# A change to a kernel

A Trainium2 kernel in Tile for eight cores. Each change is traced through the code before it is run; then its result is given, and at the end why.

## The inputs

From the reference program:

~~~python
kernel_name = 'mk_seq_preln_d1_jaxref_r4_4bebd8'
~~~

The reference program's inputs, by name, type and shape, before any split over the cores:

~~~text
L0_attn_x: bfloat16 [4, 2048, 256]
L0_attn_Wq: bfloat16 [256, 128]
L0_attn_bq: bfloat16 [128]
L0_attn_Wk: bfloat16 [256, 128]
L0_attn_bk: bfloat16 [128]
L0_attn_Wv: bfloat16 [256, 128]
L0_attn_bv: bfloat16 [128]
L0_attn_Wa: bfloat16 [256, 1]
L0_attn_ba: bfloat16 [1]
L0_attn_Wb: bfloat16 [256, 1]
L0_attn_bb: bfloat16 [1]
L0_attn_Wg: bfloat16 [256, 128]
L0_attn_bg: bfloat16 [128]
L0_attn_Wo: bfloat16 [128, 256]
L0_attn_bo: bfloat16 [256]
L0_ffn_gamma_x: bfloat16 [256]
L0_ffn_gamma_slot: bfloat16 [256]
L0_ffn_slot_embeds: bfloat16 [8, 128, 256]
L0_ffn_w1: bfloat16 [256, 1024]
L0_ffn_w2: bfloat16 [1024, 256]
~~~

## The kernel

This version passes the check below.

~~~python
import numpy as np
import ml_dtypes
import concourse.bass as bass
import concourse.tile as tile
from concourse import mybir
from concourse.libnrt import PhysicalAddress, get_dma_mask_from_physical, logical_to_physical_core_id
F32 = mybir.dt.float32
BF = mybir.dt.bfloat16
ACT = mybir.ActivationFunctionType
ALU = mybir.AluOpType
AX = mybir.AxisListType
PIECES = [[0], [1], [2], [3], [4], [5], [6], [7]]
RG = [list(range(8))]
HEAD = 78.0
ZMIN = 1e-33
CORES = ("core_a", "core_b", "hbm")
def input_shard_spec():
    return {
        "L0_attn_x": (("core_a", "core_b"), "hbm", None),
        "L0_ffn_slot_embeds": (CORES, None, None),
    }
def _constants():
    i = np.arange(128)
    ident = (i[:, None] == i[None, :]).astype(np.float32)
    ms = []
    for l in range(6):
        m = 1 << l
        bs, bt = i[:, None] // m, i[None, :] // m
        ms.append(-((bs % 2 == 0) & (bt == bs + 1)).astype(np.float32))
    return np.concatenate([ident] + ms, axis=1).astype(ml_dtypes.bfloat16)
def kernel(tc: tile.TileContext, ins: dict, outs: list) -> None:
    nc = tc.nc
    out = outs[0]
    P = 128
    NT = 8
    x = ins["L0_attn_x"]
    W = {k: ins["L0_attn_W" + k] for k in "qkvabgo"}
    b_ = {k: ins["L0_attn_b" + k] for k in "qkvabgo"}
    cst = nc.inline_tensor(_constants(), name="cst")
    odd = nc.inline_tensor(
        np.tile((np.arange(8) % 2).astype(np.float32)[:, None], (1, 128)), name="oddcore"
    )
    with tc.sbuf_pool(name="sb", bufs=1) as sb:
        ps_cm = tc.psum_pool(name="ps", bufs=1)
        ps, n1, n2 = ps_cm.__enter__(), 4, 2
        def one():
            return ps.tile([P, 512], F32, name="one", tag="one", bufs=n1)
        def oneb():
            return ps.tile([P, 1024], BF, name="oneb", tag="one", bufs=n1)
        def two():
            return ps.tile([P, 1024], F32, name="two", tag="two", bufs=n2)
        def twob():
            return ps.tile([P, 2048], BF, name="twob", tag="two", bufs=n2)
        v4 = lambda p_: p_[:, 0:512].rearrange("p (j t) -> p j t", t=P)
        G = [slice(0, 4), slice(4, 8)]
        xs = sb.tile([P, NT, 256], BF, name="xs")
        xr = x.rearrange("a (j p) d -> p (a j) d", p=P)
        for g in range(4):
            eng = nc.sync if g % 2 == 0 else nc.scalar
            eng.dma_start(out=xs[:, 2 * g:2 * g + 2, :], in_=xr[:, 2 * g:2 * g + 2, :])
        consts = sb.tile([P, 7, P], BF, name="consts")
        cr = cst[:, :].rearrange("p (l t) -> p l t", l=7)
        wq = sb.tile([P, 2, P], BF, name="wq")
        wg = sb.tile([P, 2, P], BF, name="wg")
        wkv = sb.tile([P, 2, 256], BF, name="wkv")
        wab = sb.tile([P, 2, 2], BF, name="wab")
        wo = sb.tile([P, 256], BF, name="wo")
        se = sb.tile([P, 256], BF, name="se")
        w1 = sb.tile([P, 2, 1024], BF, name="w1")
        w2 = sb.tile([P, 8, 256], BF, name="w2")
        bkv = sb.tile([1, 256], BF, name="bkv")
        bo = sb.tile([1, 256], BF, name="bo")
        bob = sb.tile([P, 256], BF, name="bob")
        bcb = sb.tile([P, 4], BF, name="bcb")
        gam = sb.tile([P, 2, 2], BF, name="gam")
        hodd = sb.tile([P, 1], F32, name="hodd")
        row = lambda h: h.rearrange("(a n) -> a n", a=1)
        wr = lambda k: W[k].rearrange("(k p) c -> p k c", p=P)
        nc.sync.dma_start(out=consts[:, 0, :], in_=cr[:, 0, :])
        nc.sync.dma_start(out=wab[:, :, 0:1], in_=wr("a"))
        nc.sync.dma_start(out=wkv[:, :, 0:128], in_=wr("k"))
        nc.scalar.dma_start(out=wab[:, :, 1:2], in_=wr("b"))
        nc.sync.dma_start(out=wkv[:, :, 128:256], in_=wr("v"))
        nc.gpsimd.dma_start(out=bcb[:, 2:3], in_=row(b_["a"]).to_broadcast([P, 1]))
        nc.gpsimd.dma_start(out=bkv[0:1, 0:128], in_=row(b_["k"]))
        nc.gpsimd.dma_start(out=bkv[0:1, 128:256], in_=row(b_["v"]))
        nc.gpsimd.dma_start(out=bcb[:, 3:4], in_=row(b_["b"]).to_broadcast([P, 1]))
        nc.gpsimd.dma_start(out=bcb[:, 0:1], in_=b_["q"].rearrange("(p n) -> p n", n=1))
        nc.gpsimd.dma_start(out=bcb[:, 1:2], in_=b_["g"].rearrange("(p n) -> p n", n=1))
        nc.sync.dma_start(out=wq[:], in_=wr("q"))
        nc.sync.dma_start(out=wg[:], in_=wr("g"))
        nc.sync.dma_start(out=se[:], in_=ins["L0_ffn_slot_embeds"].rearrange("a p d -> (a p) d"))
        nc.sync.dma_start(out=consts[:, 1:7, :], in_=cr[:, 1:7, :])
        nc.sync.dma_start(out=gam[:, 0, :], in_=ins["L0_ffn_gamma_x"].rearrange("(k p) -> p k", p=P))
        nc.sync.dma_start(out=gam[:, 1, :], in_=ins["L0_ffn_gamma_slot"].rearrange("(k p) -> p k", p=P))
        nc.sync.dma_start(out=wo[:], in_=W["o"][:, :])
        nc.sync.dma_start(out=bo[:], in_=row(b_["o"]))
        nc.sync.dma_start(out=bob[:], in_=row(b_["o"]).to_broadcast([P, 256]))
        nc.sync.dma_start(out=w1[:], in_=ins["L0_ffn_w1"].rearrange("(k p) h -> p k h", p=P))
        nc.sync.dma_start(out=w2[:], in_=ins["L0_ffn_w2"].rearrange("(k p) h -> p k h", p=P))
        ident = consts[:, 0, :]
        at_cm = tc.sbuf_pool(name="at", bufs=1)
        at = at_cm.__enter__()
        ones = sb.tile([1, P], BF, name="ones")
        nc.vector.memset(ones[:], 1.0)
        mhalf = sb.tile([P, NT], F32, name="mhalf")
        nc.vector.memset(mhalf[:], -0.5)
        warm = sb.tile([P, 512], BF, name="warm")
        nc.vector.memset(warm[:], 0.0)
        def heat(n):
            pw = one()
            for _ in range(n):
                nc.tensor.matmul(pw[:], warm[:, 0:P], warm[:], start=True, stop=True)
        Xs = [None] + [at.tile([P, NT, P], BF, name=f"X{l}") for l in range(1, 7)]
        for l in range(1, 6):
            nc.vector.memset(Xs[l][:].bitcast(F32), 0.0)
        pin = tc.keep_in_program_order
        order = tc.manual_schedule(
            engines={mybir.EngineType.PE, mybir.EngineType.DVE, mybir.EngineType.Activation, mybir.EngineType.Pool})
        order.__enter__()
        pid = nc.partition_id()
        heat(19)
        def rpow(o, i, c, op):
            nc.gpsimd.tensor_scalar(o, i, c, None, op)
            nc.gpsimd.tensor_tensor(o, o, mhalf[:, 0:o.shape[1]], ALU.pow)
        ia = at.tile([P, NT, P], BF, name="ia")
        nc.scalar.copy(out=ia[:], in_=ident.unsqueeze(1).to_broadcast([P, NT, P]))
        nc.scalar.preload_act_table_set("sigmoid_and_others")
        st = at.tile([P, NT, 6], F32, name="st1")
        mv = at.tile([P, NT, 2], F32, name="mv1")
        rstd = at.tile([P, NT], F32, name="rstd1")
        nmr = at.tile([P, NT], F32, name="nmr1")
        xn = at.tile([P, NT, 256], BF, name="xn")
        xnT = at.tile([P, 2, NT, P], BF, name="xnT")
        bc = sb.tile([P, 4], F32, name="bc")
        for g in range(2):
            sl = G[g]
            for j in range(4 * g, 4 * g + 4):
                nc.vector.bn_stats(out=st[:, j, :], in_=xs[:, j, :])
            for j in range(4 * g, 4 * g + 4):
                nc.vector.bn_aggr(out=mv[:, j, :], in_=st[:, j, :])
            rpow(rstd[:, sl], mv[:, sl, 1], 1e-5, ALU.add)
        ptx = [[None, None], [None, None]]
        pkv = []
        def kv_bias():
            for g in range(2):
                pkv.append(two()[:].rearrange("p (c j t) -> p c j t", c=2, t=P))
                for c in range(2):
                    nc.tensor.matmul(pkv[g][:, c], ones[:], bkv[:, c * P:(c + 1) * P].unsqueeze(1).to_broadcast([1, 4, P]),
                                     start=True, stop=False)
        def xnt(g, k):
            e = nc.vector.tensor_copy if k == 0 else nc.scalar.copy
            e(out=xnT[:, k, G[g], :], in_=v4(ptx[g][k]))
        for g in range(2):
            sl = G[g]
            nc.vector.scalar_tensor_tensor(nmr[:, sl], mv[:, sl, 0], -1.0, rstd[:, sl], ALU.mult, ALU.mult)
            for j in range(4 * g, 4 * g + 4):
                if j % 4 != 1:
                    if j == 7:
                        xnt(0, 0)
                    nc.vector.tensor_scalar(xn[:, j, :], xs[:, j, :], mv[:, j, 0:1], rstd[:, j:j + 1],
                                            ALU.subtract, ALU.mult)
                else:
                    nc.scalar.activation(xn[:, j, :], xs[:, j, :], ACT.Identity, bias=nmr[:, j:j + 1], scale=rstd[:, j:j + 1])
            for k in range(2):
                ptx[g][k] = oneb()
                for j in range(4 * g, 4 * g + 4):
                    nc.tensor.transpose(ptx[g][k][:, (j % 4) * P:(j % 4 + 1) * P], xn[:, j, k * P:(k + 1) * P], ident)
            if g == 0:
                kv_bias()
                heat(2)
        xnt(0, 1)
        xnt(1, 0)
        xnt(1, 1)
        nc.vector.tensor_copy(out=bc[:], in_=bcb[:])
        qT = at.tile([P, NT, P], BF, name="qT")
        gT = at.tile([P, NT, P], BF, name="gT")
        arow = at.tile([P, NT, P], F32, name="arow")
        brw = at.tile([P, NT, P], BF, name="brw")
        bcol = at.tile([P, NT], F32, name="bcol")
        a0b = at.tile([1, NT], BF, name="a0b")
        D = at.tile([P, NT, P], BF, name="D")
        Db = at.tile([P, NT, P], BF, name="Db")
        kn = at.tile([P, NT, P], BF, name="kn")
        bv_bk = at.tile([P, NT, 256], BF, name="bvbk")
        kss = at.tile([P, NT], F32, name="kss")
        kri = at.tile([P, NT], F32, name="kri")
        kjunk = at.tile([P, P], BF, name="kjunk")
        qg = at.tile([P, NT, P], BF, name="qg")
        nbg = at.tile([P, NT], F32, name="nbg")
        gC = at.tile([P, NT], F32, name="gC")
        dcol = at.tile([P, NT], F32, name="dcol")
        dk = at.tile([P, NT, P], BF, name="dk")
        gI = at.tile([P, NT, P], BF, name="gI")
        knT = at.tile([P, NT, P], BF, name="knT")
        B = at.tile([P, NT, P], BF, name="B")
        Bl = [at.tile([P, NT, P], BF, name=f"B{l}") for l in range(6)]
        T = at.tile([P, NT, P], BF, name="T")
        R = at.tile([P, NT, P], BF, name="R")
        wm = at.tile([P, 2], F32, name="wm")
        sej = at.tile([P, 256], F32, name="sej")
        xsc = at.tile([P, NT, 256], BF, name="xsc")
        woc = at.tile([P, 256], BF, name="woc")
        seT = sb.tile([P, 2, P], BF, name="seT")
        ssq = at.tile([P, 2], F32, name="ssq")
        sen = at.tile([P, 256], BF, name="sen")
        gcol = at.tile([P, 2], F32, name="gcol")
        gxc = sb.tile([P, 2], F32, name="gxc")
        SL = at.tile([P, 2, 5, P], BF, name="SL")
        MN = at.tile([P, 2, 5, 2, P], BF, name="MN")
        bc4 = lambda c, sl: c[:, sl].unsqueeze(2).to_broadcast([P, 4, P])
        fl = lambda t: t.rearrange("p j t -> p (j t)")
        mk = lambda l: consts[:, 1 + l, :].unsqueeze(1).to_broadcast([P, 4, P])
        def proj(g, kind):
            pp = one()
            for k in range(2):
                if kind in "ab":
                    lhs = wab[:, k, "ab".index(kind):"ab".index(kind) + 1].to_broadcast([P, P])
                else:
                    lhs = (wq if kind == "q" else wg)[:, k, :]
                nc.tensor.matmul(pp[:], lhs, xnT[:, k, G[g], :], start=(k == 0), stop=(k == 1))
            return pp
        def alpha(g):
            sl = G[g]
            pa = proj(g, "a")
            nc.scalar.activation(arow[:, sl, :], v4(pa), ACT.Sigmoid, bias=bc[:, 2:3])
            nc.vector.tensor_copy(out=a0b[0:1, sl], in_=arow[0:1, sl, 0])
            nc.vector.memset(arow[:, sl, 0:1], 0.0)
            nc.vector.tensor_tensor_scan(fl(D[:, sl, :]), fl(arow[:, sl, :]), fl(ia[:, sl, :]), 0.0, ALU.mult, ALU.add)
        def kv(g, c):
            cs = slice(c * P, (c + 1) * P)
            for j in range(4 * g, 4 * g + 4):
                for k in range(2):
                    nc.tensor.matmul(pkv[g][:, c, j % 4, :], xnT[:, k, j, :], wkv[:, k, cs], start=False, stop=(k == 1 and j % 4 == 3))
        def norms(g):
            for j in range(4 * g, 4 * g + 4):
                nc.scalar.activation(kjunk[:], pkv[g][:, 0, j % 4, :], ACT.Square, accum_out=kss[:, j:j + 1])
            rpow(kri[:, G[g]], kss[:, G[g]], 1e-24, ALU.max)
        def keys(g):
            nc.vector.tensor_mul(kn[:, G[g], :], pkv[g][:, 0], bc4(kri, G[g]))
            pt = oneb()
            for j in range(4 * g, 4 * g + 4):
                nc.tensor.transpose(pt[:, (j % 4) * P:(j % 4 + 1) * P], kn[:, j, :], ident)
            return pt
        def keys_t(g, pt):
            nc.vector.tensor_copy(out=knT[:, G[g], :], in_=v4(pt))
            pb2 = one()
            for j in range(4 * g, 4 * g + 4):
                nc.tensor.matmul(pb2[:, (j % 4) * P:(j % 4 + 1) * P], knT[:, j, :], knT[:, j, :], start=True, stop=True)
            return pb2
        def beta(g):
            pb = proj(g, "b")
            nc.scalar.activation(brw[:, G[g], :], v4(pb), ACT.Sigmoid, bias=bc[:, 3:4])
        def gram(g, pb2):
            nc.vector.tensor_mul(B[:, G[g], :], v4(pb2), Db[:, G[g], :])
            nc.vector.tensor_mul(Bl[0][:, G[g], :], B[:, G[g], :], mk(0))
        def level0(g):
            pt = one()
            nc.tensor.matmul(pt[:], ident, ia[:, G[g], :], start=True, stop=False)
            for j in range(4 * g, 4 * g + 4):
                nc.tensor.matmul(pt[:, (j % 4) * P:(j % 4 + 1) * P], Bl[0][:, j, :], ident, start=False, stop=(j % 4 == 3))
            nc.scalar.copy(out=T[:, G[g], :], in_=v4(pt))
        def level0_r(g):
            sl = G[g]
            nc.vector.tensor_mul(Bl[1][:, sl, :], B[:, sl, :], mk(1))
            nc.vector.tensor_add(R[:, sl, :], ia[:, sl, :], Bl[0][:, sl, :])
        def beta_v(js):
            for j in js:
                nc.scalar.activation(bv_bk[:, j, 0:P], pkv[j // 4][:, 1, j % 4, :], ACT.Copy, scale=bcol[:, j:j + 1])
        alpha(0)
        alpha(1)
        kv(0, 0)
        kv(1, 0)
        norms(0)
        norms(1)
        beta(0)
        beta(1)
        kv(0, 1)
        kv(1, 1)
        pz = one()
        for j in range(NT):
            for k in range(2):
                nc.tensor.matmul(pz[:, j:j + 1], xnT[:, k, j, :], wab[:, k, 1:2], start=(k == 0), stop=(k == 1))
        heat(1)
        nc.vector.tensor_copy(out=dcol[:], in_=D[:, :, P - 1])
        t0 = keys(0)
        heat(1)
        nc.vector.tensor_mul(Db[:, G[0], :], D[:, G[0], :], brw[:, G[0], :])
        p0 = keys_t(0, t0)
        heat(2)
        t1 = keys(1)
        nc.scalar.activation(bcol[:], pz[:, 0:NT], ACT.Sigmoid, bias=bc[:, 3:4])
        beta_v(range(0, 6))
        gram(0, p0)
        heat(1)
        level0(0)
        beta_v(range(6, 8))
        nc.vector.tensor_mul(Db[:, G[1], :], D[:, G[1], :], brw[:, G[1], :])
        p1 = keys_t(1, t1)
        heat(2)
        level0_r(0)
        gram(1, p1)
        level0_r(1)
        for l in range(3, 6):
            for g in range(2):
                nc.gpsimd.tensor_mul(Bl[l][:, G[g], :], B[:, G[g], :], mk(l))
        for g in range(2):
            nc.gpsimd.tensor_mul(dk[:, G[g], :], kn[:, G[g], :], bc4(dcol, G[g]))
        for g in range(2):
            nc.vector.tensor_mul(Bl[2][:, G[g], :], B[:, G[g], :], mk(2))
        pg, pgv = [], []
        def gamma_col():
            pc = one()
            for j in range(NT):
                nc.tensor.matmul(pc[:, j:j + 1], D[0:1, j, :], a0b[0:1, j:j + 1], start=True, stop=True)
            nc.vector.scalar_tensor_tensor(nbg[:], pc[:, 0:NT], -1.0, bcol[:], ALU.mult, ALU.mult)
        def gamma_row(g):
            if g == 0:
                pg.append(two())
                pgv.append(pg[0][:].rearrange("p (j t) -> p j t", t=P))
            for j in range(4 * g, 4 * g + 4):
                nc.tensor.matmul(pg[0][:, j * P:(j + 1) * P], a0b[0:1, j:j + 1].to_broadcast([1, P]), D[0:1, j, :], start=True, stop=True)
            if g == 1:
                nc.vector.tensor_copy(out=gC[:], in_=pgv[0][:, :, P - 1])
        def bk(js):
            for j in js:
                nc.vector.tensor_scalar(bv_bk[:, j, P:256], kn[:, j, :], nbg[:, j:j + 1], None, ALU.mult)
        pqg = {}
        def qg_mm(kind, g, ks=(0, 1)):
            if g == 0 and 0 in ks:
                pqg[kind] = two()
            for k in ks:
                nc.tensor.matmul(pqg[kind][:, 512 * g:512 * g + 512], (wq if kind == "q" else wg)[:, k, :], xnT[:, k, G[g], :],
                                 start=(k == 0), stop=(k == 1))
        def q_out(h):
            nc.scalar.activation(qT[:, 2 * h:2 * h + 2, :], pqg["q"][:, 256 * h:256 * h + 256].rearrange("p (j t) -> p j t", t=P),
                                 ACT.Identity, bias=bc[:, 0:1])
        def g_out(g):
            return nc.scalar.activation(gT[:, G[g], :], v4(pqg["g"][:, 512 * g:512 * g + 512]), ACT.Sigmoid, bias=bc[:, 1:2])
        def q_gamma(g):
            return nc.vector.tensor_mul(qg[:, G[g], :], qT[:, G[g], :], pgv[0][:, G[g], :])
        heat1 = lambda: heat(1)
        def embed_norm():
            nc.scalar.activation(sej[:], se[:], ACT.Square, accum_out=ssq[:, 0:1])
            rpow(ssq[:, 1:2], ssq[:, 0:1], 1e-24, ALU.max)
        def slot_embeds():
            nc.vector.tensor_scalar(sen[:], se[:], ssq[:, 1:2], None, ALU.mult)
            nc.vector.tensor_copy(out=gxc[:], in_=gam[:, 0, :])
            nc.vector.scalar_tensor_tensor(gcol[:], gam[:, 0, :], 16.0, gam[:, 1, :], ALU.mult, ALU.mult)
            pt = oneb()
            for k in range(2):
                nc.tensor.transpose(pt[:, k * P:(k + 1) * P], sen[:, k * P:(k + 1) * P], ident)
            for k in range(2):
                nc.vector.tensor_scalar(seT[:, k, :], pt[:, k * P:(k + 1) * P], gcol[:, k:k + 1], None, ALU.mult)
        def centre(which):
            src, dst = (wo, woc) if which == 0 else (bob, bob)
            nc.scalar.activation(sej[:], src[:], ACT.Copy, scale=-1.0 / 256, accum_out=wm[:, which:which + 1])
            e = nc.gpsimd if which == 0 else nc.vector
            e.tensor_scalar(dst[:], src[:], wm[:, which:which + 1], None, ALU.add)
        def centred(js):
            for j in js:
                nc.vector.scalar_tensor_tensor(xsc[:, j, :], xs[:, j, :], mv[:, j, 0:1], bob[:], ALU.subtract, ALU.add)
        def state_init():
            for g in range(2):
                nc.gpsimd.tensor_mul(gI[:, G[g], :], ia[:, G[g], :], bc4(gC, G[g]))
            nc.gpsimd.memset(SL[:, :, 0, :], 0.0)
            for h in range(2):
                nc.gpsimd.tensor_copy(out=MN[:, h, 0, :, :], in_=ia[:, 0:2, :])
            nc.gpsimd.dma_start(out=hodd[:], in_=odd[bass.ds(pid, 1), :].rearrange("a p -> p a"))
        side = {
            1: ([gamma_col], [lambda: gamma_row(0), lambda: centred((5, 6))]),
            2: ([lambda: gamma_row(1), embed_norm], [state_init, lambda: bk(range(0, 4))]),
            3: ([lambda: qg_mm("q", 0, (0,)), lambda: centre(0)], [lambda: qg_mm("q", 0, (1,)), lambda: bk(range(4, 8)), lambda: centred((7, 0, 1))]),
            4: ([lambda: q_out(0), lambda: qg_mm("q", 1, (0,))], [lambda: qg_mm("q", 1, (1,)), slot_embeds, lambda: centred((2, 3))]),
            5: ([lambda: q_out(1), heat1], [lambda: q_gamma(0)]),
            6: ([], [lambda: q_out(2), lambda: q_out(3)]),
        }
        for l in range(1, 7):
            m = 1 << l
            X = Xs[l]
            def cols(t, j0, j1, par):
                v = t[:, j0:j1, :].rearrange("p j (n two m) -> p (j n) two m", two=2, m=m)
                return v[:, :, par, :]
            def pv(p_):
                return p_[:, 0:256].rearrange("p (n m) -> p n m", m=m)
            def pj(p_, j):
                n = 64 // m
                return pv(p_)[:, (j % 4) * n:(j % 4 + 1) * n, :]
            if l < 6:
                for g in range(2):
                    if l == 1 and g == 1:
                        centre(1)
                        level0(1)
                        heat(1)
                    px = one()
                    for j in range(4 * g, 4 * g + 4):
                        nc.tensor.matmul(pj(px, j), Bl[l][:, j, :], cols(T, j, j + 1, 0), start=True, stop=True)
                    nc.scalar.copy(out=cols(X, 4 * g, 4 * g + 4, 0), in_=pv(px))
                for f in side[l][0]:
                    f()
                for g in range(2):
                    js = range(4 * g, 4 * g + 4)
                    pr = one()
                    for j in js:
                        nc.tensor.matmul(pj(pr, j), X[:, j, :], cols(R, j, j + 1, 1), start=True, stop=True)
                    ptt = one()
                    nc.tensor.matmul(pv(ptt), ident, cols(T, 4 * g, 4 * g + 4, 0), start=True, stop=False)
                    for j in js:
                        nc.tensor.matmul(pj(ptt, j), R[:, j, :], cols(X, j, j + 1, 0), start=False, stop=(j % 4 == 3))
                    nc.scalar.copy(out=cols(T, 4 * g, 4 * g + 4, 0), in_=pv(ptt))
                    nc.vector.tensor_add(cols(R, 4 * g, 4 * g + 4, 1), cols(R, 4 * g, 4 * g + 4, 1), pv(pr))
                for f in side[l][1]:
                    f()
            else:
                H = slice(64, 128)
                for g in range(2):
                    px = one()
                    for j in range(4 * g, 4 * g + 4):
                        nc.tensor.matmul(px[H, (j % 4) * 64:(j % 4 + 1) * 64], B[0:64, j, H], T[0:64, j, 0:64], start=True, stop=True)
                    nc.scalar.activation(X[H, G[g], 0:64], px[H, 0:256].rearrange("p (j t) -> p j t", t=64), ACT.Copy, scale=-1.0)
                for g in range(2):
                    pr = one()
                    for j in range(4 * g, 4 * g + 4):
                        nc.tensor.matmul(pr[0:64, (j % 4) * 64:(j % 4 + 1) * 64], X[H, j, 0:64], R[H, j, H], start=True, stop=True)
                    nc.vector.tensor_copy(out=R[0:64, G[g], H], in_=pr[0:64, 0:256].rearrange("p (j t) -> p j t", t=64))
                for f in side[l][1]:
                    f()
        order.__exit__(None, None, None)
        seTall = sb.tile([P, 8, 2, P], BF, name="seTall")
        with tc.collective(replica_groups=RG, shared_outs=[seTall[:]], sems=1) as cc:
            (r,) = cc.sems
            inc = cc.remote_dma_broadcast_einops(seTall[:], seT[:], remote_sem=r, repeat="R p k f -> S p R k f")
            cc.wait_inc(r, inc, acquire=[seTall[:]])
        order = tc.manual_schedule(engines={mybir.EngineType.PE, mybir.EngineType.DVE, mybir.EngineType.Activation})
        order.__enter__()
        uw = at.tile([P, NT, 256], BF, name="uw")
        nwT = at.tile([P, NT, P], BF, name="nwT")
        Pm = at.tile([P, NT, P], BF, name="Pm")
        for h in (0, 2, 1, 3):
            pu = one()
            for jj in range(2):
                j = 2 * h + jj
                nc.tensor.matmul(pu[:, jj * 256:(jj + 1) * 256], R[:, j, :], bv_bk[:, j, :], start=True, stop=True)
            e = nc.scalar.copy if h in (0, 1) else nc.vector.tensor_copy
            e(out=uw[:, 2 * h:2 * h + 2, :], in_=pu[:].rearrange("p (j t) -> p j t", t=256))
        for h in (0, 2, 1, 3):
            pp = one()
            s2 = slice(2 * h, 2 * h + 2)
            nc.tensor.matmul(pp[:, 0:256], ident, gI[:, s2, :], start=True, stop=False)
            for jj in range(2):
                j = 2 * h + jj
                nc.tensor.matmul(pp[:, jj * P:(jj + 1) * P], uw[:, j, P:256], dk[:, j, :], start=False, stop=(jj == 1))
            e = nc.vector.tensor_copy if h in (0, 1) else nc.scalar.copy
            e(out=Pm[:, s2, :], in_=pp[:, 0:256].rearrange("p (j t) -> p j t", t=P))
        Ssend = at.tile([P, P], BF, name="Ssend")
        pw = two()
        for c in range(4):
            for h in range(2):
                j = 4 * h + c
                pz = one()
                if c < 3:
                    nc.tensor.matmul(pz[:, P:256], Pm[:, j, :], MN[:, h, c, 0, :], start=True, stop=True)
                nc.tensor.matmul(pz[:, 256:384], MN[:, h, c, 0, :], Pm[:, j, :], start=True, stop=True)
                if c < 3:
                    nc.scalar.copy(out=MN[:, h, c + 1, :, :], in_=pz[:, P:384].rearrange("p (a t) -> p a t", t=P))
                else:
                    nc.scalar.copy(out=MN[:, h, 4, 1, :], in_=pz[:, 256:384])
                ps_ = one()
                nc.tensor.matmul(ps_[:, 0:P], dk[:, j, :], uw[:, j, 0:P], start=True, stop=(c == 0))
                if c > 0:
                    nc.tensor.matmul(ps_[:, 0:P], Pm[:, j, :], SL[:, h, c, :], start=False, stop=not (c == 3 and h == 1))
                if c == 3 and h == 1:
                    nc.tensor.matmul(ps_[:, 0:P], MN[:, 1, 4, 1, :], SL[:, 0, 4, :], start=False, stop=True)
                    nc.vector.tensor_copy(out=Ssend[:], in_=ps_[:, 0:P])
                else:
                    nc.vector.tensor_copy(out=SL[:, h, c + 1, :], in_=ps_[:, 0:P])
            if c < 2:
                for j in range(4 * c, 4 * c + 4):
                    nc.tensor.matmul(pw[:, j * P:(j + 1) * P], bv_bk[:, j, P:256], R[:, j, :], start=True, stop=True)
                nc.vector.tensor_copy(out=nwT[:, G[c], :], in_=v4(pw[:, 512 * c:512 * c + 512]))
        order.__exit__(None, None, None)
        Sall = at.tile([P, 8, P], BF, name="Sall")
        sin = at.tile([P, P], BF, name="sin")
        S4 = at.tile([P, P], BF, name="S4")
        with tc.collective(replica_groups=RG, shared_outs=[Sall[:]], sems=1) as cc:
            (r,) = cc.sems
            inc = cc.remote_dma_broadcast_einops(Sall[:], Ssend[:], remote_sem=r, repeat="R p f -> S p R f")
            cc.wait_inc(r, inc, acquire=[Sall[:]])
        V1 = at.tile([P, NT, P], BF, name="V1")
        S0 = at.tile([P, NT, P], BF, name="S0")
        UT = at.tile([P, NT, P], BF, name="UT")
        PT = at.tile([P, NT, P], BF, name="PT")
        oT = sb.tile([P, NT, P], BF, name="oT")
        order = tc.manual_schedule(engines={mybir.EngineType.PE, mybir.EngineType.DVE, mybir.EngineType.Activation})
        order.__enter__()
        pv1 = two()
        for g in range(2):
            for c in range(4):
                j = 4 * g + c
                i = nc.tensor.matmul(pv1[:, j * P:(j + 1) * P], MN[:, g, c, 0, :], nwT[:, j, :], start=True, stop=True)
                if j == 0:
                    pin(i)
            e = nc.vector.tensor_copy if g == 1 else nc.scalar.copy
            e(out=V1[:, G[g], :], in_=v4(pv1[:, 512 * g:512 * g + 512]))
        q_gamma(1)
        centred((4,))
        for g in range(2):
            pg1 = one()
            for k in range(2):
                nc.tensor.matmul(pg1[:], wg[:, k, :], xnT[:, k, G[g], :], start=(k == 0), stop=(k == 1))
            nc.scalar.activation(gT[:, G[g], :], v4(pg1), ACT.Sigmoid, bias=bc[:, 1:2])
        p4s = one()
        nc.tensor.matmul(p4s[:, 0:P], ident, SL[:, 0, 4, :], start=True, stop=False)
        pus = [two(), two()]
        for g in range(2):
            for c in range(4):
                j = 4 * g + c
                o = pus[g][:, c * P:(c + 1) * P]
                nc.tensor.matmul(o, bv_bk[:, j, 0:P], R[:, j, :], start=(c == 0), stop=False)
                nc.tensor.matmul(o, SL[:, g, c, :], nwT[:, j, :], start=False, stop=False)
                nc.tensor.matmul(pus[g][:, 512 + c * P:512 + (c + 1) * P], SL[:, g, c, :], ident, start=(c == 0), stop=False)
        def xt_start(o, g, k):
            for j in range(4 * g, 4 * g + 4):
                nc.tensor.matmul(o[:, (j % 4) * P:(j % 4 + 1) * P], xsc[:, j, k * P:(k + 1) * P], ident, start=(j % 4 == 0), stop=False)
        even = (pid // 2) * 2
        nc.vector.tensor_scalar(sin[:], Sall[:, bass.ds(even, 1), :].rearrange("p a f -> p (a f)"), hodd[:], None, ALU.mult)
        junk = sb.tile([P, 1], F32, name="junk")
        nc.scalar.activation(junk[:], ident[:, 0:1], ACT.Exp, scale=0.0)
        nc.tensor.matmul(p4s[:, 0:P], MN[:, 0, 4, 1, :], sin[:], start=False, stop=True)
        nc.vector.tensor_copy(out=S4[:], in_=p4s[:, 0:P])
        st2 = sb.tile([P, NT, 6], F32, name="st2")
        mv2 = sb.tile([P, NT, 2], F32, name="mv2")
        r2 = sb.tile([P, NT], F32, name="r2")
        x1 = sb.tile([P, NT, 256], F32, name="x1")
        xc = sb.tile([P, NT, 256], BF, name="xc")
        xcT = sb.tile([P, 2, NT, P], BF, name="xcT")
        for g in range(2):
            s_ = sin if g == 0 else S4
            nc.tensor.matmul(pus[g][:, 0:512], s_[:], V1[:, G[g], :], start=False, stop=True)
            (nc.vector.tensor_copy if g == 0 else nc.scalar.copy)(out=UT[:, G[g], :], in_=v4(pus[g]))
        for g in range(2):
            s_ = sin if g == 0 else S4
            nc.tensor.matmul(pus[g][:, 512:1024], s_[:], MN[:, g, 0:4, 1, :], start=False, stop=True)
            nc.scalar.copy(out=S0[:, G[g], :], in_=pus[g][:, 512:1024].rearrange("p (j t) -> p j t", t=P))
        px = [[one()[:] for k in range(2)], None]
        for k in range(2):
            xt_start(px[0][k], 0, k)
        q = lambda p_, j: p_[:, (j % 4) * P:(j % 4 + 1) * P]
        for g in range(2):
            p4 = one()
            for j in range(4 * g, 4 * g + 4):
                nc.tensor.matmul(q(p4, j), UT[:, j, :], qT[:, j, :], start=True, stop=True)
            nc.vector.tensor_mul(PT[:, G[g], :], v4(p4), D[:, G[g], :])
        def xc_start(g):
            t = two()
            for h in range(2):
                nc.tensor.matmul(t[:, 512 * h:512 * h + 512], ident, xsc[:, 4 * g + 2 * h:4 * g + 2 * h + 2, :], start=True, stop=False)
            return t
        for g in range(2):
            p5 = one()
            for j in range(4 * g, 4 * g + 4):
                nc.tensor.matmul(q(p5, j), kn[:, j, :], PT[:, j, :], start=True, stop=False)
                nc.tensor.matmul(q(p5, j), S0[:, j, :], qg[:, j, :], start=False, stop=True)
            nc.vector.tensor_mul(oT[:, G[g], :], v4(p5), gT[:, G[g], :])
        py = [xc_start(0), None]
        def xt_end(g):
            for k in range(2):
                nc.tensor.matmul(px[g][k], woc[:, k * P:(k + 1) * P], oT[:, G[g], :], start=False, stop=True)
            for k in range(2):
                e = nc.vector.tensor_copy if k == 0 else nc.scalar.copy
                e(out=xcT[:, k, G[g], :], in_=v4(px[g][k]))
        def xc_end(g):
            for jj in range(4):
                nc.tensor.matmul(py[g][:, jj * 256:(jj + 1) * 256], oT[:, 4 * g + jj, :], woc[:], start=False, stop=(jj % 2 == 1))
            nc.scalar.copy(out=xc[:, G[g], :], in_=py[g][:].rearrange("p (j t) -> p j t", t=256))
        xt_end(0)
        xc_end(0)
        t = two()
        px[1] = [t[:, 0:512], t[:, 512:1024]]
        for k in range(2):
            xt_start(px[1][k], 1, k)
        xt_end(1)
        py[1] = xc_start(1)
        xc_end(1)
        order.__exit__(None, None, None)
        ps_cm.__exit__(None, None, None)
        ps_cm = tc.psum_pool(name="psb", bufs=1, reuse_waits="tile")
        ps, n1, n2 = ps_cm.__enter__(), 2, 3
        def ln2(g):
            sl = G[g]
            for j in range(4 * g, 4 * g + 4):
                nc.vector.bn_stats(out=st2[:, j, :], in_=xc[:, j, :])
            for j in range(4 * g, 4 * g + 4):
                nc.vector.bn_aggr(out=mv2[:, j, :], in_=st2[:, j, :])
            rpow(r2[:, sl], mv2[:, sl, 1], 3.90625e-32, ALU.max)
        at_cm.__exit__(None, None, None)
        ff_cm = tc.sbuf_pool(name="ff", bufs=1, reuse_waits="tile")
        ff = ff_cm.__enter__()
        E1 = ff.tile([P, NT, 1024], BF, name="E1")
        nm = ff.tile([P, NT], F32, name="nm")
        nm1 = ff.tile([P, NT], F32, name="nm1")
        z1 = ff.tile([P, NT], F32, name="z1")
        xw = ff.tile([P, NT, 257], BF, name="xw")
        wt = ff.tile([P, NT], F32, name="wt")
        wr2 = ff.tile([P, NT], F32, name="wr2")
        cn4 = ff.tile([P, 1], F32, name="cn4")
        cb = ff.tile([P, 1], BF, name="cb")
        cr1 = ff.tile([1, 1], BF, name="cr1")
        cneg = ff.tile([P, 1], F32, name="cneg")
        ET = ff.tile([P, 8, 1024], BF, name="ET")
        with tc.manual_schedule(engines={mybir.EngineType.DVE, mybir.EngineType.Activation}):
            ln2(0)
            for j in range(NT):
                pl = two()
                for k in range(2):
                    for h in range(2):
                        nc.tensor.matmul(pl[:, h * 512:(h + 1) * 512], xcT[:, k, j, :], seTall[:, 4 * h:4 * h + 4, k, :],
                                         start=(k == 0), stop=(k == 1))
                if j == 3:
                    ln2(1)
                nc.vector.tensor_reduce(nm[:, j:j + 1], pl[:], AX.X, ALU.max, negate=True)
                nc.gpsimd.tensor_tensor(nm1[:, j:j + 1], nm[:, j:j + 1], r2[:, j:j + 1], ALU.mult)
                nc.scalar.activation(E1[:, j, :], pl[:], ACT.Exp, bias=nm1[:, j:j + 1], scale=r2[:, j:j + 1], accum_out=z1[:, j:j + 1])
        nc.vector.tensor_reduce(cn4[:], nm1[:], AX.X, ALU.min)
        nc.vector.tensor_scalar(cb[:], cn4[:], HEAD, None, ALU.add)
        pt = oneb()
        nc.tensor.transpose(pt[0:1, 0:P], cb[:], ident)
        nc.vector.tensor_reduce(cr1[:], pt[0:1, 0:P], AX.X, ALU.min)
        pc = one()
        nc.tensor.matmul(pc[:, 0:1], ones[:], cr1[:], start=True, stop=True)
        nc.vector.tensor_copy(out=cneg[:], in_=pc[:, 0:1])
        nc.scalar.activation(wt[:], nm1[:], ACT.Exp, scale=-1.0, bias=cneg[:])
        nc.vector.tensor_mul(wr2[:], wt[:], r2[:])
        for j in range(NT):
            nc.vector.tensor_scalar(xw[:, j, 0:256], xc[:, j, :], wr2[:, j:j + 1], None, ALU.mult)
            if j == 0:
                nc.vector.tensor_copy(out=xw[:, :, 256], in_=wt[:])
        nc.vector.reciprocal(z1[:], z1[:])
        def transpose_e1(j0):
            pt = twob()
            for jj in range(2):
                for e in range(8):
                    o = 1024 * jj + e * P
                    nc.tensor.transpose(pt[:, o:o + P], E1[:, j0 + jj, e * P:(e + 1) * P], ident)
            return pt
        def store_et(pt, j0, copy):
            for jj in range(2):
                j = j0 + jj
                copy(out=ET[:, :, j * P:(j + 1) * P], in_=pt[:, 1024 * jj:1024 * jj + 1024].rearrange("p (e t) -> p e t", t=P))
        for j0 in (0, 2):
            store_et(transpose_e1(j0), j0, nc.scalar.copy)
        stg = ff.tile([P, 8, 260], BF, name="stg")
        rcv = ff.tile([P, 8, 260], BF, name="rcv")
        prc = ff.tile([P, 8, 256], BF, name="prc")
        zs = ff.tile([P, 8], F32, name="zs")
        rz = ff.tile([P, 8], F32, name="rz")
        bad = ff.tile([P, 1], F32, name="bad")
        bad8 = ff.tile([P, 8], F32, name="bad8")
        nc.vector.tensor_copy(out=stg[:, :, 258], in_=cneg[:].to_broadcast([P, 8]))
        for e in range(8):
            pd = one()
            for j in range(NT):
                nc.tensor.matmul(pd[:, 0:257], E1[:, j, e * P:(e + 1) * P], xw[:, j, :], start=(j == 0), stop=(j == NT - 1))
            nc.vector.tensor_scalar(zs[:, e:e + 1], pd[:, 256:257], 1e-36, None, ALU.max)
            nc.vector.reciprocal(rz[:, e:e + 1], zs[:, e:e + 1])
            if e % 2:
                nc.scalar.activation(stg[:, e, 0:256], pd[:, 0:256], ACT.Copy, scale=rz[:, e:e + 1])
            else:
                nc.vector.tensor_scalar(stg[:, e, 0:256], pd[:, 0:256], rz[:, e:e + 1], None, ALU.mult)
        nc.vector.tensor_copy(out=stg[:, :, 256], in_=zs[:])
        nc.vector.tensor_sub(stg[:, :, 257], zs[:], stg[:, :, 256])
        nc.vector.tensor_scalar(bad8[:], zs[:], ZMIN, None, ALU.is_lt)
        nc.vector.tensor_reduce(bad[:], bad8[:], AX.X, ALU.add)
        nc.vector.tensor_copy(out=stg[:, :, 259], in_=bad[:].to_broadcast([P, 8]))
        evs = [ff.tile([P, 8, 256], BF, name=f"ev{j}") for j in range(NT)]
        flag = ff.tile([1, 1], mybir.dt.int32, name="flag")
        onec = ff.tile([P, 1], BF, name="onec")
        nc.vector.memset(onec[:], 1.0)
        fsum = ff.tile([P, 1], BF, name="fsum")
        def tail(first):
            hT = ff.tile([P, 8, 512], BF, name="hT", tag="hT")
            stp = ff.tile([P, 4, 256], BF, name="stp", tag="stp")
            with tc.collective(replica_groups=RG, shared_outs=[rcv[:], prc[:]] + [e[:] for e in evs], sems=2 * NT + 4) as cc:
                body(first, hT, stp, cc)
        def body(first, hT, stp, cc):
            ov = out.rearrange("b (h j p) d -> j p (b h) d", h=2, p=P)
            s_rcv, s_prc, s_end, s_loc = cc.sems[2 * NT:2 * NT + 4]
            left = cc.remote_sem_update_broadcast(s_end).ins
            inc = cc.remote_dma_broadcast_einops(rcv[:], stg[:], remote_sem=s_rcv, rearrange="R p S f -> S p R f")
            cc.wait_inc(s_rcv, inc, acquire=[rcv[:]])
            if first:
                for h in range(4):
                    pxx = one()
                    nc.tensor.matmul(pxx[:], ident, xs[:, 2 * h:2 * h + 2, :], start=True, stop=False)
                    nc.tensor.matmul(pxx[:].rearrange("p (j t) -> p j t", t=256), ones[:], bo[:].unsqueeze(1).to_broadcast([1, 2, 256]),
                                     start=False, stop=False)
                    for jj in range(2):
                        nc.tensor.matmul(pxx[:, jj * 256:(jj + 1) * 256], oT[:, 2 * h + jj, :], wo[:], start=False, stop=(jj == 1))
                    nc.scalar.copy(out=x1[:, 2 * h:2 * h + 2, :], in_=pxx[:].rearrange("p (j t) -> p j t", t=256))
            pts = [(transpose_e1(j0), j0) for j0 in (4, 6)] if first else []
            with tc.manual_schedule(engines={mybir.EngineType.DVE, mybir.EngineType.Activation}):
                lsv = rcv[:].rearrange("p (b h) f -> p b h f", h=2)
                wgt = ff.tile([P, 4, 2], F32, name="wgt", tag="wgt")
                zz = ff.tile([P, 4, 2], F32, name="zz", tag="zz")
                dc = ff.tile([P, 4], F32, name="dc", tag="dc")
                nc.vector.tensor_sub(dc[:], lsv[:, :, 0, 258], lsv[:, :, 1, 258])
                nc.scalar.activation(dc[:], dc[:], ACT.Exp, scale=0.5)
                nc.scalar.activation(junk[:], z1[:, 0:1], ACT.Gelu, scale=0.0)
                nc.vector.tensor_add(zz[:], lsv[:, :, :, 256], lsv[:, :, :, 257])
                nc.vector.reciprocal(zz[:, :, 0], zz[:, :, 0])
                nc.vector.tensor_mul(zz[:], zz[:], dc[:].unsqueeze(2).to_broadcast([P, 4, 2]))
                nc.vector.tensor_mul(dc[:], zz[:, :, 0], zz[:, :, 1])
                nc.vector.tensor_scalar(dc[:], dc[:], 1e30, 1.0, ALU.min, ALU.add)
                nc.vector.reciprocal(wgt[:, :, 0], dc[:])
                nc.vector.tensor_scalar(wgt[:, :, 1], wgt[:, :, 0], -1.0, 1.0, ALU.mult, ALU.add)
                dg = ff.tile([P, 4, 2, P], BF, name="dg", tag="dg")
                slT = ff.tile([P, 2, 4, P], BF, name="slT", tag="slT")
                for b in range(4):
                    nc.vector.tensor_scalar(dg[:, b, 0, :], ident, wgt[:, b, 0:1], None, ALU.mult)
                    nc.scalar.activation(dg[:, b, 1, :], ident, ACT.Copy, scale=wgt[:, b, 1:2])
                for k in range(2):
                    pm = one()
                    for b in range(4):
                        for h in range(2):
                            nc.tensor.matmul(pm[:, b * P:(b + 1) * P], rcv[:, 2 * b + h, k * P:(k + 1) * P], dg[:, b, h, :],
                                             start=(h == 0), stop=(h == 1))
                    if k == 0:
                        nc.vector.tensor_scalar(slT[:, k, :, :], v4(pm), gxc[:, k:k + 1], None, ALU.mult)
                    else:
                        nc.scalar.activation(slT[:, k, :, :], v4(pm), ACT.Copy, scale=gxc[:, k:k + 1])
                for pt, j0 in pts:
                    store_et(pt, j0, nc.vector.tensor_copy)
            for g in range(2):
                po = one()
                cs = slice(256 * g, 256 * g + 256)
                for i in range(8):
                    ph = two()
                    for k in range(2):
                        nc.tensor.matmul(ph[:, 0:256], w1[:, k, i * P:(i + 1) * P], slT[:, k, 2 * g:2 * g + 2, :],
                                         start=(k == 0), stop=(k == 1))
                    nc.scalar.activation(hT[:, i, cs], ph[:, 0:256], ACT.Gelu)
                    for bb in range(2):
                        b = 2 * g + bb
                        nc.tensor.matmul(po[:, bb * 256:(bb + 1) * 256], hT[:, i, b * P:(b + 1) * P], w2[:, i, :],
                                         start=(i == 0 and bb == 0), stop=(i == 7 and bb == 1))
                nc.vector.tensor_copy(out=stp[:, 2 * g, :], in_=po[:, 0:256])
                nc.scalar.copy(out=stp[:, 2 * g + 1, :], in_=po[:, 256:512])
                for arm in tc.SwitchCoreId([mybir.EngineType.Pool]):
                    rank = arm.logical % 8
                    node = arm.node_id_4
                    phys = lambda r: logical_to_physical_core_id(arm.logical - rank + r, node, trn_type="TRN2")
                    for r in range(4 * g, 4 * g + 4):
                        pa = PhysicalAddress.from_phys(phys(r), node_id=node)
                        cc.remote_dma(prc[:, rank, :], stp[:, r // 2, :], remote_sem=s_prc, local_sem=s_loc, pid=pa.pnc, routing_id=pa.rid,
                                      dma_engine_mask=get_dma_mask_from_physical(arm.pa.phys, phys(r)))
                    if g == 1:
                        inc = sum(bin(get_dma_mask_from_physical(phys(r), arm.pa.phys)).count("1") for r in range(8))
                        cc.wait_inc(s_prc, inc, acquire=[prc[:]])
            if first:
                nc.vector.tensor_reduce(bad[:], rcv[:, :, 259], AX.X, ALU.add)
                nc.vector.tensor_copy(out=fsum[:], in_=bad[:])
                pf = one()
                nc.tensor.matmul(pf[0:1, 0:1], fsum[:], onec[:], start=True, stop=True)
                nc.vector.tensor_copy(out=flag[:], in_=pf[0:1, 0:1])
            for pc_ in PIECES:
                for j in pc_:
                    pc = two() if j % 2 else one()
                    for e in range(8):
                        nc.tensor.matmul(pc[:, 0:256], ET[:, e, j * P:(j + 1) * P], prc[:, e, :], start=(e == 0), stop=(e == 7))
                    nc.vector.scalar_tensor_tensor(evs[j][:, 0, :], pc[:, 0:256], z1[:, j:j + 1], x1[:, j, :], ALU.mult, ALU.add)
                for arm in tc.SwitchCoreId([mybir.EngineType.Pool]):
                    rank = arm.logical % 8
                    node = arm.node_id_4
                    root = arm.logical - rank
                    dst = logical_to_physical_core_id(root, node, trn_type="TRN2")
                    phys = lambda r: logical_to_physical_core_id(root + r, node, trn_type="TRN2")
                    sent = sum(bin(get_dma_mask_from_physical(arm.pa.phys, phys(r))).count("1") for r in range(8))
                    if rank:
                        pa = PhysicalAddress.from_phys(dst, node_id=node)
                        for j in pc_:
                            cc.remote_dma(evs[j][:, rank, :], evs[j][:, 0, :], remote_sem=cc.sems[2 * j + rank // 4], local_sem=s_loc, pid=pa.pnc,
                                          routing_id=pa.rid, dma_engine_mask=get_dma_mask_from_physical(arm.pa.phys, dst))
                    else:
                        cc.wait_entry_barrier(synchronizes=[evs[pc_[0]][:, 1:4, :]])
                        for j in pc_:
                            for h in range(2):
                                inc = sum(
                                    bin(get_dma_mask_from_physical(logical_to_physical_core_id(root + r, node, trn_type="TRN2"), dst)).count("1")
                                    for r in range(max(4 * h, 1), 4 * h + 4))
                                cc.wait_inc(cc.sems[2 * j + h], inc, acquire=[evs[j][:, 4 * h:4 * h + 4, :]])
                    if pc_ is PIECES[-1]:
                        if rank:
                            sent += NT * bin(get_dma_mask_from_physical(arm.pa.phys, dst)).count("1")
                        cc.wait_inc(s_loc, sent, acquire_for_writing=[stp[:]] + [e[:, 0:1, :] for e in evs], block_collective=True)
            cc.wait_inc(s_end, left.remote_sem_inc(), acquire=[stg[:]])
            with tc.If(pid == 0):
                for j in range(NT):
                    for h in range(2):
                        eng = nc.sync if h == 0 else nc.scalar
                        eng.dma_start(out=ov[j][:, 4 * h:4 * h + 4, :], in_=evs[j][:, 4 * h:4 * h + 4, :])
        tail(True)
        def exact_dispatch():
            xh = ff.tile([P, NT, 256], BF, name="xh")
            for j in range(NT):
                nc.vector.tensor_scalar(xh[:, j, :], xc[:, j, :], r2[:, j:j + 1], None, ALU.mult)
            for k in range(2):
                for g in range(2):
                    pt = oneb()
                    for j in range(4):
                        nc.tensor.transpose(pt[:, j * P:(j + 1) * P], xh[:, 4 * g + j, k * P:(k + 1) * P], ident)
                    nc.vector.tensor_copy(out=xcT[:, k, G[g], :], in_=v4(pt))
            for e in range(8):
                pl = two()
                for h in range(2):
                    for k in range(2):
                        nc.tensor.matmul(pl[:, h * 512:(h + 1) * 512], seTall[:, e, k, :], xcT[:, k, 4 * h:4 * h + 4, :],
                                         start=(k == 0), stop=(k == 1))
                nms = ff.tile([P, 1], F32, name="nms", tag="nms", bufs=2)
                nc.vector.tensor_reduce(nms[:], pl[:], AX.X, ALU.max, negate=True)
                nc.vector.tensor_copy(out=stg[:, e, 258:259], in_=nms[:])
                nc.vector.tensor_copy(out=nms[:], in_=stg[:, e, 258:259])
                E2T = ff.tile([P, 1024], BF, name="E2T", tag="E2T", bufs=2)
                nc.scalar.activation(E2T[:], pl[:], ACT.Exp, bias=nms[:], accum_out=zs[:, e:e + 1])
                pt = oneb()
                for j in range(NT):
                    nc.tensor.transpose(pt[:, j * P:(j + 1) * P], E2T[:, j * P:(j + 1) * P], ident)
                E2 = ff.tile([P, NT, P], BF, name="E2", tag="E2", bufs=2)
                nc.vector.tensor_copy(out=E2[:], in_=pt[:].rearrange("p (j t) -> p j t", t=P))
                pd = one()
                for j in range(NT):
                    nc.tensor.matmul(pd[:, 0:256], E2[:, j, :], xh[:, j, :], start=(j == 0), stop=(j == NT - 1))
                nc.vector.reciprocal(rz[:, e:e + 1], zs[:, e:e + 1])
                nc.vector.tensor_scalar(stg[:, e, 0:256], pd[:, 0:256], rz[:, e:e + 1], None, ALU.mult)
            nc.vector.tensor_copy(out=stg[:, :, 256], in_=zs[:])
            nc.vector.tensor_sub(stg[:, :, 257], zs[:], stg[:, :, 256])
        need = nc.values_load(flag[0:1, 0:1], min_val=0, max_val=8192)
        with tc.If(need > 0):
            exact_dispatch()
            tail(False)
        ff_cm.__exit__(None, None, None)
        ps_cm.__exit__(None, None, None)
~~~

## The check

Each version is built for the chip and then run in the instruction-level simulator with its race detector on. The run must end, and the outputs must be finite and agree with the reference within bounds. A version can fail by a data race, a semaphore race, a deadlock, NaN or inf, wrong values, a read of memory that it has not written, or a refusal by the build. The simulator fills memory that was never written with NaN and refuses most reads of bytes that still belong to an earlier tile. Tile gives a tile its slot at its first write; tiles of one tag take their slots in the order in which the code first writes them, while other ready work may be reordered; a deadlock over slots is found when the kernel is built.

## Change 1, to the kernel above

~~~diff
--- before.py
+++ after.py
@@ -454,6 +454,11 @@
             e(out=Pm[:, s2, :], in_=pp[:, 0:256].rearrange("p (j t) -> p j t", t=P))
         Ssend = at.tile([P, P], BF, name="Ssend")
         pw = two()
+        pus = [two(), None]
+        def u_start(g):
+            for c in range(4):
+                j = 4 * g + c
+                nc.tensor.matmul(pus[g][:, c * P:(c + 1) * P], bv_bk[:, j, 0:P], R[:, j, :], start=(c == 0), stop=False)
         for c in range(4):
             for h in range(2):
                 j = 4 * h + c
@@ -470,6 +475,8 @@
                 if c > 0:
                     nc.tensor.matmul(ps_[:, 0:P], Pm[:, j, :], SL[:, h, c, :], start=False, stop=not (c == 3 and h == 1))
                 if c == 3 and h == 1:
+                    pus[1] = two()
+                    u_start(1)
                     nc.tensor.matmul(ps_[:, 0:P], MN[:, 1, 4, 1, :], SL[:, 0, 4, :], start=False, stop=True)
                     nc.vector.tensor_copy(out=Ssend[:], in_=ps_[:, 0:P])
                 else:
@@ -478,6 +485,8 @@
                 for j in range(4 * c, 4 * c + 4):
                     nc.tensor.matmul(pw[:, j * P:(j + 1) * P], bv_bk[:, j, P:256], R[:, j, :], start=True, stop=True)
                 nc.vector.tensor_copy(out=nwT[:, G[c], :], in_=v4(pw[:, 512 * c:512 * c + 512]))
+            elif c == 2:
+                u_start(0)
         order.__exit__(None, None, None)
         Sall = at.tile([P, 8, P], BF, name="Sall")
         sin = at.tile([P, P], BF, name="sin")
@@ -493,32 +502,27 @@
         oT = sb.tile([P, NT, P], BF, name="oT")
         order = tc.manual_schedule(engines={mybir.EngineType.PE, mybir.EngineType.DVE, mybir.EngineType.Activation})
         order.__enter__()
-        pv1 = two()
-        for g in range(2):
+        for g in range(2):
+            pv1 = one()
             for c in range(4):
                 j = 4 * g + c
-                i = nc.tensor.matmul(pv1[:, j * P:(j + 1) * P], MN[:, g, c, 0, :], nwT[:, j, :], start=True, stop=True)
+                i = nc.tensor.matmul(pv1[:, c * P:(c + 1) * P], MN[:, g, c, 0, :], nwT[:, j, :], start=True, stop=True)
                 if j == 0:
                     pin(i)
             e = nc.vector.tensor_copy if g == 1 else nc.scalar.copy
-            e(out=V1[:, G[g], :], in_=v4(pv1[:, 512 * g:512 * g + 512]))
-        q_gamma(1)
-        centred((4,))
-        for g in range(2):
+            e(out=V1[:, G[g], :], in_=v4(pv1))
             pg1 = one()
             for k in range(2):
                 nc.tensor.matmul(pg1[:], wg[:, k, :], xnT[:, k, G[g], :], start=(k == 0), stop=(k == 1))
             nc.scalar.activation(gT[:, G[g], :], v4(pg1), ACT.Sigmoid, bias=bc[:, 1:2])
+        centred((4,))
+        for g in range(2):
+            for c in range(4):
+                j = 4 * g + c
+                nc.tensor.matmul(pus[g][:, c * P:(c + 1) * P], SL[:, g, c, :], nwT[:, j, :], start=False, stop=False)
+                nc.tensor.matmul(pus[g][:, 512 + c * P:512 + (c + 1) * P], SL[:, g, c, :], ident, start=(c == 0), stop=False)
         p4s = one()
         nc.tensor.matmul(p4s[:, 0:P], ident, SL[:, 0, 4, :], start=True, stop=False)
-        pus = [two(), two()]
-        for g in range(2):
-            for c in range(4):
-                j = 4 * g + c
-                o = pus[g][:, c * P:(c + 1) * P]
-                nc.tensor.matmul(o, bv_bk[:, j, 0:P], R[:, j, :], start=(c == 0), stop=False)
-                nc.tensor.matmul(o, SL[:, g, c, :], nwT[:, j, :], start=False, stop=False)
-                nc.tensor.matmul(pus[g][:, 512 + c * P:512 + (c + 1) * P], SL[:, g, c, :], ident, start=(c == 0), stop=False)
         def xt_start(o, g, k):
             for j in range(4 * g, 4 * g + 4):
                 nc.tensor.matmul(o[:, (j % 4) * P:(j % 4 + 1) * P], xsc[:, j, k * P:(k + 1) * P], ident, start=(j % 4 == 0), stop=False)
@@ -543,8 +547,7 @@
             nc.tensor.matmul(pus[g][:, 512:1024], s_[:], MN[:, g, 0:4, 1, :], start=False, stop=True)
             nc.scalar.copy(out=S0[:, G[g], :], in_=pus[g][:, 512:1024].rearrange("p (j t) -> p j t", t=P))
         px = [[one()[:] for k in range(2)], None]
-        for k in range(2):
-            xt_start(px[0][k], 0, k)
+        xt_start(px[0][0], 0, 0)
         q = lambda p_, j: p_[:, (j % 4) * P:(j % 4 + 1) * P]
         for g in range(2):
             p4 = one()
@@ -556,6 +559,8 @@
             for h in range(2):
                 nc.tensor.matmul(t[:, 512 * h:512 * h + 512], ident, xsc[:, 4 * g + 2 * h:4 * g + 2 * h + 2, :], start=True, stop=False)
             return t
+        xt_start(px[0][1], 0, 1)
+        q_gamma(1)
         for g in range(2):
             p5 = one()
             for j in range(4 * g, 4 * g + 4):
~~~

### Trace

1. Hunks in order.
 - Before the `c` loop: `pus = [two(), None]` and `u_start(g)`, four matmuls into the first bank of `pus[g]`.
 - At `c == 3 and h == 1`: `pus[1] = two()` and `u_start(1)`, placed before the last `ps_` matmul and the `Ssend` copy.
 - At `c == 2`: `u_start(0)`.
 - After the collective: `pv1` changes from one `two()` to two `one()` tiles; `gT` projections join that loop; `q_gamma(1)` leaves; the remaining `pus` matmuls come before `p4s`; the old `pus = [two(), two()]` goes.
 - `xt_start(px[0][1], 0, 1)` moves to after the `PT` loop, followed by `q_gamma(1)`.
 The tags touched are "one" (4 slots of one bank) and "two" (2 slots of two banks). No semaphore or DRAM tensor changes.

2. PSUM budget. `[P, 512]` F32 is 2048 bytes, one bank; `[P, 1024]` F32 is two. With `n1, n2 = 4, 2`, that is 4 + 4 = 8 banks, all that PSUM has according to the Trainium skill's page on PSUM. No tag or `bufs` value changes, so the sum stays at 8. There is no third "two" slot to draw on.

3. Accumulation in `pus[g]`. `u_start` sets `start=(c == 0)` on columns 0:128 of the first bank, and c = 1..3 write with start False. The `first_mm` clears the bits of the whole bank once, so 128:512 overwrite. Afterwards `SL x nwT` adds with start False, and `s_ x V1` adds with `stop=True`. Columns 512:1024 are the other bank and get their own `start=(c == 0)`. Values are the same sum as before; nothing else may set `first_mm` in the first bank while the tile is live. The arithmetic stands.

4. Operands of `u_start`. `bv_bk[:, j, 0:P]` is written by `beta_v`, and `R` is finished at level 6, both before the first collective. `pw` and `uw` already read the same two tiles. TensorE reads SBUF and writes PSUM, so the operands are legal.

5. Slots of tag "two", in first-write order. `kv_bias` writes `pkv[0]` and `pkv[1]`. Next is `pg[0]`, first written by `gamma_row(0)` in `side[1]`, then `pqg["q"]`, first written by `qg_mm("q", 0, (0,))` in `side[3]`. Call the slot that holds `pg[0]` slot A and the one that holds `pqg["q"]` slot B.
 - Both `pkv` tiles have their last reads in `keys` and `beta_v`, before `gamma_row(0)`.
 - `pqg["q"]` is last read by `q_out(2)` and `q_out(3)` in `side[6]`. Slot B is then free.
 - `pw` takes slot B. Its readers are the two `nwT` copies at c = 0 and c = 1. After the second, slot B is free again.
 - `pus[0]` is created early, but its first write is `u_start(0)` at the end of c = 2. It takes slot B. Its last readers are the `UT` and `S0` copies of g = 0, far after the second collective.
 - `pus[1]` is first written by `u_start(1)` at c = 3, h = 1. Only slot A could serve it.

6. When is slot A free? The tile is `pg[0]`, viewed through `pgv[0]`. Its readers are `gC` (`pgv[0][:, :, P - 1]`), `q_gamma(0)` in `side[5]`, and `q_gamma(1)`, which reads `pgv[0][:, G[1], :]`. A search for another call of `q_gamma(1)` in the new text finds just the one after `xt_start(px[0][1], 0, 1)`. The release of `pg[0]` waits for that DVE instruction.
 Before the change, `q_gamma(1)` followed the `V1` copies and preceded the first write of either `pus` tile. `pw` and `pv1` passed through slot B in turn, so the two `pus` tiles found both slots in reach. That arrangement is now gone.

7. Can `q_gamma(1)` run before `u_start(1)`? Its own inputs `qT` and `pg[0]` are ready after level 6, so only queue order could hold it. Both regions sit inside `tc.manual_schedule` with PE, DVE and Activation, which keeps the code's order on those engines.
 In the second region the DVE queue has, ahead of `q_gamma(1)`: the `V1` copy for g = 1, `centred((4,))`, `tensor_scalar(sin[:], Sall[...], hodd[:], ...)`, `S4`, `UT` and the two `PT` multiplies.
 `sin` reads `Sall`, which comes from the collective that sends `Ssend`. `Ssend` is copied from `ps_` after `matmul(ps_, MN[:, 1, 4, 1, :], SL[:, 0, 4, :], ..., stop=True)`. That matmul stands on the PE queue directly after `u_start(1)`.

8. The cycle, link by link: the first matmul of `u_start(1)` waits for slot A; slot A waits for `q_gamma(1)`; `q_gamma(1)` waits behind `sin` on DVE; `sin` waits for `Sall`; `Sall` waits for `Ssend`; `Ssend` waits for the PE matmul behind `u_start(1)`. Could `pus[1]` take slot B instead? `pus[0]` holds it until the `UT` and `S0` copies, which need `sin` and so sit behind the same PE matmul. Neither slot can open, whichever free slot the allocator prefers.

9. The remaining places. Tag "one" in the second region: `pv1`, `pg1`, `pv1`, `pg1`, `p4s`, `px[0][0]`, two `p4`, `px[0][1]`, two `p5`. Each `pv1` and `pg1` is read at once by its copy. At the `p5` loop `px[0][0]` and `px[0][1]` hold two slots and two remain, which suffices. At c = 3 the open `ps_` tile and its neighbours use "one" and are not part of the cycle. `qg[:, G[1]]` is written by `q_gamma(1)` just before the `p5` loop that reads it, so that move alone reads nothing unwritten. `pv1` columns `c * P` reach 512, within one bank.

10. Weighing. The only fault is the slot cycle in tag "two", and it holds on every schedule since each link is a data edge, a tile release or a fixed queue order. A deadlock over slots is found when the kernel is built, ahead of any values. The forecast is that the build reports a deadlock at `pus[1]`, with `pg[0]` kept alive by the late `q_gamma(1)`.

Verdict before the run: it deadlocks (chance of passing: 3 in 100).

### Result

The version deadlocked.

~~~text
concourse.bass_interp.DeadlockException: Deadlock detected!
Tile two_876 (needed by I-877, InstMatmult from kernel.py::461) is waiting for a slot of tag 'two' (without tag= or offset=, a tile's tag is its name) of pool 'ps' (bufs=2); all of that tag's slots are held by two_520, two_802.
If the tiles on a line above must be live at the same time, raise bufs= for their tag or give some of them another tag.
Core 0, ins I-878, InstMatmult from kernel.py::461 deadlocked waiting for instruction I-877, InstMatmult from kernel.py::461 to start in instruction I-878
Core 0, ins I-879, InstMatmult from kernel.py::461 deadlocked waiting for instruction I-878, InstMatmult from kernel.py::461 to start in instruction I-879
Core 0, ins I-881, InstMatmult from kernel.py::480 deadlocked waiting for instruction I-880, InstMatmult from kernel.py::461 to start in instruction I-881
Core 0, ins I-882, InstTensorCopy from kernel.py::481 deadlocked waiting for instruction I-881, InstMatmult from kernel.py::480 to complete in instruction I-882
Core 0, ins I-889, InstRemoteDMABroadcastHostgenTriggerAnt from kernel.py::496 deadlocked waiting for instruction I-882, InstTensorCopy from kernel.py::481 to complete in instruction I-889
Core 0, ins I-890, InstRemoteWaitInc from kernel.py::497 deadlocked waiting for instruction I-889, InstRemoteDMABro
~~~

## Trying a fix

Steps 5 to 8 found this: `two_876` is `pus[1]`, wanted by I-877 in `u_start`; the holders `two_520` and `two_802` are likely `pg[0]` and `pus[0]`. I-881 and I-882 feed `Ssend`; the message is cut after I-890. `q_gamma(1)` must precede the `Ssend` copy on DVE.

~~~diff
--- before.py
+++ after.py
@@ -488,4 +488,5 @@
             elif c == 2:
                 u_start(0)
+                q_gamma(1)
         order.__exit__(None, None, None)
         Sall = at.tile([P, 8, P], BF, name="Sall")
@@ -561,5 +562,4 @@
             return t
         xt_start(px[0][1], 0, 1)
-        q_gamma(1)
         for g in range(2):
             p5 = one()
~~~

With `q_gamma(1)` at c == 2, the last read of `pg[0]` needs only `qT` and `pg[0]`, ready after level 6, so `pus[1]` gets its slot while `pus[0]` keeps the other. PSUM stays at 8 banks, and `qg` is written before `p5`. The remaining risk is a fault hidden behind the first one, in accumulation groups kept open across the collective or in the reordered "one" tiles; the slot counts there suffice. Chance of passing: 90 in 100.

The patched version passed the check.

The run confirms that releasing `pg[0]` early enough opens a slot for `pus[1]`; the patched version was not run on a chip. The patch cures the cycle. It gives up one part of the change, the late place of `q_gamma(1)`, and keeps both `u_start` calls ahead of `Ssend`. The code also shows the end of `side[6]`, after `q_out(3)`, as a place for the call; no run tested that.

## Why change 1 failed

A slot opens only after the old tile's last reader, and manual order forbids moving that reader forward. The message shows both of the tag's slots held; that a slot opens after the last use of its tile is Tile's rule for releases, and the fixed order comes from the `tc.manual_schedule` regions. In the kernel before the change `q_gamma(1)` depended on no `pus` tile, and no `pus` matmul stood ahead of `Ssend`.

On a chip. The build stops while the instructions are being ordered, so no program exists and nothing reaches a chip.

The trace in hindsight. The forecast was right. Steps 6 to 8 decided it and hold: `pg[0]` has one late reader, that reader stands behind `sin` on DVE, and `sin` depends on the PE matmul behind `u_start(1)`.

The tile names in the message carry only numbers, so which tiles hold the slots rests on the code's order of creation and release. The failing version's build stopped before the sums of step 3 and the "one" slots of step 9 were put to the test. The patched version keeps both and passed, which agrees with those steps.

To carry over. When a change moves a tile's first write earlier or an old tile's last reader later in a manually ordered region, list the holders of every slot of that tag and check that, for at least one slot, the holder's last reader does not wait, through data or queue order, for the new write or for work queued behind it.
